# A change to a kernel

A Trainium2 kernel in raw Bass. Each change is traced through the code before it is run; then its result is given, and at the end why.

## The inputs

From the reference program:

~~~python
kernel_name = 'mk_early_fusion_d2_tok_img256_r4_02622d'
~~~

The reference program's inputs, by name, type and shape:

~~~text
x: float32 [8, 3, 64, 64]
txt: float32 [8, 77, 64]
L0_tok_ln1_g: float32 [192]
L0_tok_ln1_b: float32 [192]
L0_tok_W1: float32 [192, 64]
L0_tok_b1: float32 [64]
L0_tok_ln2_g: float32 [64]
L0_tok_ln2_b: float32 [64]
L0_tok_Wp1: float32 [64, 64]
L0_tok_bp1: float32 [64]
L0_tok_lnp_g: float32 [64]
L0_tok_lnp_b: float32 [64]
L0_tok_Wp2: float32 [64, 64]
L0_tok_bp2: float32 [64]
L0_attn_ln_g: float32 [64]
L0_attn_ln_b: float32 [64]
L0_attn_w_qkv: float32 [64, 768]
L0_attn_w_out: float32 [256, 64]
L0_attn_b_out: float32 [64]
L0_attn_res_kernel: float32 [8, 1, 33, 1]
L0_ffn_Wr: float32 [64, 8]
L0_ffn_br: float32 [8]
L0_ffn_ln_g: float32 [8, 64]
L0_ffn_ln_b: float32 [8, 64]
L0_ffn_W1: float32 [8, 64, 256]
L0_ffn_b1: float32 [8, 256]
L0_ffn_W2: float32 [8, 256, 64]
L0_ffn_b2: float32 [8, 64]
L1_attn_e: float32 [4, 512, 64]
L1_attn_p: float32 [512, 64]
L1_attn_ln_scale: float32 [64]
L1_attn_W_q: float32 [8, 64, 64]
L1_attn_W_k: float32 [8, 64, 64]
L1_attn_W_v: float32 [8, 64, 64]
L1_attn_W_o: float32 [64, 512]
L1_attn_gamma: float32 [1, 8, 1, 1]
L1_ffn_sW1: float32 [64, 64]
L1_ffn_sb1: float32 [64]
L1_ffn_sW2: float32 [64, 128]
L1_ffn_sb2: float32 [128]
L1_ffn_sW3: float32 [128, 64]
L1_ffn_sb3: float32 [64]
L1_ffn_eW1: float32 [4, 64, 128]
L1_ffn_eb1: float32 [4, 128]
L1_ffn_eW2: float32 [4, 128, 64]
L1_ffn_eb2: float32 [4, 64]
L1_ffn_eW3: float32 [4, 64, 64]
L1_ffn_eb3: float32 [4, 64]
L1_ffn_gW: float32 [64, 4]
L1_ffn_gb: float32 [4]
~~~

## The kernel

This version passes the check below. Parts that the changes do not touch are left out, as marked.

~~~python
import itertools
from contextlib import ExitStack
import numpy as np
import concourse.bass as bass
from concourse import mybir
F32 = mybir.dt.float32
F32R = mybir.dt.float32r
ALU = mybir.AluOpType
ACT = mybir.ActivationFunctionType
AX = mybir.AxisListType
B = 8
D = 64
# ... lines 13 to 15 left out
N = COPIES * NI + NX
# ... lines 17 to 21 left out
U = NI + NX + 1
UT = U // 2
BP = B // 2
KP = 96
UL = U + KP
H = 8
DH = 32
# ... lines 29 to 31 left out
T0W = (COPIES - 1) * NI + UT + HALO
T1C = (COPIES - 1) * NI + UT - HALO
# ... lines 34 to 38 left out
ITERS = 6
# ... lines 40 to 42 left out
EH = 256
# ... lines 44 to 88 left out
W_P1, W_P2, W_QKV, W_S1, W_S2, W_E1, W_Q, W_K, W_VT, W_OT, W_F1 = (
    0, 64, 128, 1664, 1728, 1856, 2368, 2880, 3392, 3904, 4416)
W_W = 4416 + E0 * EH
QKV = 3 * H * DH
M_VT, M_OT = 0, W_OT - W_VT
X_B1, X_SB2, X_EB1, X_EB2, X_GAM, X_GAR, X_BR, X_GB, X_S3, X_E2, X_E3, X_WO, X_F2, X_B2, X_SB3, X_EB3 = (
    0, 16, 17, 21, 23, 31, 33, 41, 45, 109, 365, 621, 749, 1773, 1777, 1778)
X_RB, X_GW = 1780, 1780 + 2 * E0
X_W = X_GW + 2 * E1
def program(nc, xpatch, txt, w1, ln1, vec, mat, wide, const, taps, out):
    with ExitStack() as ctx:
        def sb(name, shape, dt=F32):
            return ctx.enter_context(nc.sbuf_tensor(name, shape, dt))
        sems = {}
        def sem(name):
            if name not in sems:
                sems[name] = nc.alloc_semaphore(name=name)
            return sems[name]
        def phase_over():
            done = [sems.pop(name) for name in list(sems)]
            nc.clear_and_free_semaphores(done)
            nc.all_engine_barrier()
        PS = ctx.enter_context(nc.psum_tensor("PS", [128, 8, 512], F32))
        CO = sb("CO", [128, C_W])
        VE = sb("VE", [128, V_W])
        MA = sb("MA", [128, W_Q])
        MF = sb("MF", [128, E0 * EH])
        MQ = sb("MQ", [128, 2 * H * D])
        HALVES = (slice(0, D), slice(D, 128))
        WI = sb("WI", [128, X_W])
        ident = CO[:, C_ID:C_ID + 128]
        NG = sb("NG", [128, H + 2])
        FB1 = sb("FB1", [128, 2 * E0])
        WU = sb("WU", [1, 3])
        ZK = sb("ZK", [128, 512], F32R)
        CD = sb("CD", [128, D])
        WV = sb("WV", [128, H * D])
        WQ = sb("WQ", [128, H * D])
        W2 = sb("W2", [128, 2, H, D])
# ... lines 128 to 133 stand in the diff
        AA = sb("AA", [128, B, H, SW])
        first = ExitStack()
        def fs(name, shape, dt=F32):
            return first.enter_context(nc.sbuf_tensor(name, shape, dt))
        TP = fs("TP", [128, H, T0W + N - T1C])
        HU = fs("HU", [128, BP, U])
        XL = fs("XL", [128, BP, U])
        MV = fs("MV", [D, W_F1 - W_VT])
        HX = fs("HX", [128, BP, U])
        XAP = fs("XAP", [128, BP, UL])
        def spin(n, bank=7, low=0):
            for _ in range(n):
                if low:
                    nc.tensor.matmul(PS[low:128, bank, 0:256], ZK[:, 0:128 - low].bitcast(F32), ZK[:, 0:256].bitcast(F32),
                                     start=True, stop=True)
                else:
                    nc.tensor.matmul(PS[:, bank, :], ZK[:, 0:128], ZK[:, :], start=True, stop=True)
        def col(t, c, p=128, n=1):
            return t[0:p, c:c + n]
        def warm(function, n=0):
            nc.scalar.activation(WU[:, n:n + 1], CO[0:1, 0:1], function)
        S = ExitStack()
        def ts(name, shape, dt=F32):
            return S.enter_context(nc.sbuf_tensor(name, shape, dt))
        XA0 = ts("XA0", [128, 512])
        XA1 = ts("XA1", [D, 512])
        XC0 = ts("XC0", [128, 512])
        XC1 = ts("XC1", [D, 512])
        XQ0 = ts("XQ0", [128, 512])
        XQ1 = ts("XQ1", [D, 512])
        G1A = ts("G1A", [128, 2])
        G1B = ts("G1B", [D, 2])
        W1A = ts("W1A", [128, D])
        W1B = ts("W1B", [D, D])
        WCA, WGA, PC1, PG1 = (ts(n, [128, D]) for n in ("WCA", "WGA", "PC1", "PG1"))
        WCB, WGB = (ts(n, [D, D]) for n in ("WCB", "WGB"))
# ... lines 170 to 177 left out
        PL = ts("PL", [128, BP, NL - 1])
# ... lines 179 to 183 left out
        with nc.Block() as block:
            @block.sync
            def _(sp):
# ... lines 187 to 191 left out
                sp.dma_start(MA[:, 0:W_QKV], mat[:, 0:W_QKV]).then_inc(sem("token_mats"), 16)
                sp.dma_start(HU[:, :, NI:NI + NX], txt.rearrange("f (b n) -> f b n", b=BP)).then_inc(sem("text"), 16)
                sp.dma_start(MA[:, W_QKV:W_Q], mat[:, W_QKV:W_Q]).then_inc(sem("mats"), 16)
# ... lines 195 to 208 left out
            def _(act):
# ... lines 210 to 214 left out
                def centred(k, dst, src, rows):
# ... lines 216 to 218 left out
                    nc.scalar.activation(dst[:, :], src, ACT.Identity, bias=MN[0:rows, k:k + 1]).then_inc(sem("w_cent"), 1)
# ... lines 220 to 236 left out
                nc.scalar.copy(CB[:, 0:1], PS[:, 3, 0:1]).then_inc(sem("b1"), 1)
# ... lines 238 to 243 left out
                centred(2, PC1, MA[:, W_P1:W_P1 + D], 128)
                nc.scalar.mul(PG1[:, :], PC1[:, :], VE[:, V_G2:V_G2 + 1]).then_inc(sem("p1_prep"), 1)
                act.wait_ge(sem("bp1_mm"), 1)
                nc.scalar.copy(CB[:, 1:2], PS[:, 6, 0:1]).then_inc(sem("bp1"), 1)
# ... lines 248 to 266 left out
                for n in (1, 0):
                    act.wait_ge(sem("a_inv"), 2 - n)
                    nc.scalar.copy(AW[:, n, 0, :, :], AI[:, n, 0, :].unsqueeze(2).broadcast_to([TA, 6, D])
# ... lines 270 to 274 left out
                for c in range(2):
                    s = slice(2 * c, 2 * c + 2)
                    act.wait_ge(sem("a_norm"), c + 1)
                    nc.scalar.activation(XAP[:, s, 0:U - 1],
# ... lines 279 to 281 left out
                    nc.scalar.activation(XAP[:, s, one + 1:one + 90], PL[:, s, 1:90], ACT.Identity, scale=V3[:, 0:1],
                                         bias=VE[:, V_BA:V_BA + 1])
                    nc.scalar.activation(XAP[:, s, one:one + 1], PL[:, s, 0:1], ACT.Identity, scale=V3[:, 0:1],
# ... lines 285 to 288 left out
            def _(pool):
                nc.gpsimd.memset(ZK[:, :].bitcast(F32), 0.0).then_inc(sem("idle_tile"), 1)
                pool.wait_ge(sem("idle_tile"), 1)
                for k, pad in enumerate((HU[:, :, U - 1:U], XAP[:, :, U - 1:U + 1], XAP[:, :, U + NL:UL], HT[:, :, N:NP],
# ... lines 293 to 300 left out
            def _(pe):
# ... lines 302 to 311 left out
                for o, half in enumerate(HALVES):
                    nc.tensor.matmul(PS[half, 2, 0:HC], WGA[:, :], XC0[:, sides[o]], start=True, stop=False)
                for o, half in enumerate(HALVES):
# ... lines 315 to 317 left out
                for o, half in enumerate(HALVES):
                    nc.tensor.matmul(PS[half, 1, 0:HC], avp[:, 0:D], XQ0[:, sides[o]], start=True, stop=False)
                for o, half in enumerate(HALVES):
# ... lines 321 to 323 left out
                for half in HALVES:
# ... lines 325 to 333 left out
                for half in HALVES:
# ... lines 335 to 339 left out
                for half in HALVES:
# ... lines 341 to 346 left out
                for half in HALVES:
                    last = nc.tensor.matmul(PS[half, 0, 0:HC], MA[half, W_P2:W_P2 + D], TC[half, :], start=True, stop=True)
# ... lines 349 to 381 left out
            def _(dve):
# ... lines 383 to 387 left out
                v.tensor_tensor(XC0[:, :], XA0[:, :], PS[:, 0, :], ALU.subtract).then_inc(sem("p_cent"), 1)
                v.tensor_tensor(XC1[:, :], XA1[:, :], PS[0:D, 0, :], ALU.subtract).then_inc(sem("p_cent"), 1)
                dve.wait_ge(sem("token_mats"), 16)
                v.tensor_reduce(MN[:, 2:3], MA[:, W_P1:W_P1 + D], AX.X, ALU.add, negate=True).then_inc(sem("w_sum"), 1)
# ... lines 392 to 445 left out
        def within(name, rows, n):
            own = flat[0:rows, places[name] - sizes[name]:places[name]]
            return own.rearrange("p (k n) -> p k n", n=n)
# ... lines 449 to 468 left out
        def logits(p, weights, n, bank=LOGITS):
# ... lines 470 to 481 left out
        def roots(dst, src, twice):
            return nc.scalar.activation(dst, src, ACT.Sqrt, scale=1.0 + EPS if twice else 1.0,
                                        bias=col(CO, C_EPS2 if twice else C_EPS, TT))
        def widened(p, n):
            k = slice(p * KT, (p + 1) * KT)
            return nc.scalar.copy(LSW[:, k, :], LST[:, n, k].unsqueeze(2).broadcast_to([TT, KT, D]))
# ... lines 488 to 494 left out
        def high_weights(p, n, bank):
            return nc.scalar.copy(WT[0:2 * n, p, :], PS[0:2 * n, bank, 0:NP])
        def low_weights(p, n, bank):
            return nc.vector.tensor_tensor(WT[32:32 + 2 * n, p, :], PS[0:2 * n, bank, 0:NP], WT[0:2 * n, p, :], ALU.subtract)
        def router_read(dve, tag, bias, n):
# ... lines 500 to 509 left out
            nc.vector.tensor_tensor(RD[:, :, 0:n], L, RM[:, 0, :].unsqueeze(2).broadcast_to([TT, KS, n]), ALU.subtract
                                    ).then_inc(sem(tag + "_sub"), 1)
        def router_dve(dve, tag, n, gates):
# ... lines 513 to 534 left out
            if gates:
# ... lines 536 to 538 left out
                v.tensor_tensor(D_, T, wide(RM[:, 2, :]), ALU.subtract).then_inc(sem(tag + "_gsub"), 1)
# ... lines 540 to 545 left out
        def ranked(dve, tag, pairs, bank, part):
# ... lines 547 to 571 left out
            else:
# ... lines 573 to 575 left out
                step(v.tensor_tensor(apart, O1, O2, ALU.subtract))
                step(v.tensor_tensor(O1, O1, O2, ALU.add))
                step(v.tensor_tensor(top, top, second, ALU.subtract), "_gap")
# ... lines 579 to 609 left out
            nc.vector.reciprocal(LST[:, 0:norms, :], LST[:, 0:norms, :]).then_inc(sem(tag + "_inv"), 1)
            dve.wait_ge(sem(tag + "_inv"), 1)
            dve.wait_ge(sem(tag + "_logit"), BP)
            router_read(dve, router, bias, n)
            for p in range(BP):
                dve.wait_ge(sem(tag + "_spread"), p + 1)
                dve.wait_ge(sem(tag + "_kept"), p + 1)
                normalised(p, 4 + p % 2).then_inc(sem(tag + "_done"), 1)
        S = ExitStack()
        QM = ts("QM", [128, 2, UL])
        KM = ts("KM", [128, 2, UL])
        VU = ts("VU", [128, 3, 2, H * DH])
        M3 = ts("M3", [NL, 2, 4])
        E3 = ts("E3", [NL, H, U])
        Z3 = ts("Z3", [NL, 4, H])
        P3 = ts("P3", [128, 2, H, NL])
        M1 = ts("M1", [UT, 4, 4])
        E1_ = ts("E1_", [UT, H, 2, NL])
        P1 = ts("P1", [UT, 2 * H, NL])
        Z1 = ts("Z1", [UT, 3, 2 * H])
        PT = ts("PT", [128, 2, H, U])
        ST = ts("ST", [128, 2, H, SW])
        NN = ts("NN", [128, H, SW])
        STD = ts("STD", [128, 3 * 8 * KP])
        SA, TD = (STD[0:NL, k * H * SW:(k + 1) * H * SW].rearrange("p (h n) -> p h n", h=H) for k in range(2))
        UU = ts("UU", [128, 2, H, DH])
        OC = ts("OC", [128, 2, N])
        QL = STD[:, :].rearrange("p (s j b n) -> p s j b n", s=3, j=4, b=2)
        DD = ts("DD", [NL, 2, 4, NL])
        EE = ts("EE", [NL, 2, 2 * H, NL])
        MX = ts("MX", [NL, 4, 4])
        ZZ = ts("ZZ", [NL, 2, 3, 2 * H])
        ZR = ts("ZR", [NL, 2, 2 * H])
        CX = ts("CX", [DH, 3])
        CT = ts("CT", [NL, 1])
        CG = ts("CG", [DH, DH])
# ... lines 646 to 651 stand in the diff
        NORMS = 3
        PADS = 6
        STEPS = 2 * ITERS
        heads4 = lambda x: x.rearrange("p (g n) -> p g n", g=4)
        by_row = lambda x: x.rearrange("p (k r) n -> p r k n", k=2)
        SMALL = slice(NL, SW)
        def upto(b, n, k):
            return b * n + k
        def qkv(b):
            return W_QKV + b % 2 * QKV
        def bank(b, x):
            return x + 4 if b == 0 else x
        def value_bank(b):
            return 3 if b else 5
        def quad(b, rows, width):
            return PS[0:rows, bank(b, 0):bank(b, 0) + 4, 0:width]
        with nc.Block() as block:
            @block.tensor
            def _(pe):
                def project(b):
                    if b > 1:
# ... lines 673 to 691 stand in the diff
                        pe.wait_ge(sem("f_pt"), 2)
                    pe.wait_ge(sem("f_q"), upto(b, 1, 1))
                    pe.wait_ge(sem("f_k"), upto(b, 1, 1))
                    pe.wait_ge(sem("f_vu"), upto(b, 1, 1))
                    if b == 0:
                        pe.wait_ge(sem("n_qk"), B)
                    for hh in range(2):
                        for r in range(4):
                            rows = slice(32 * r, 32 * r + 32)
                            last = nc.tensor.matmul(PS[0:NL, bank(b, r), hh * U:(hh + 1) * U], QM[rows, hh, U:U + NL],
                                                    KM[rows, hh, 0:U], start=True, stop=True)
                    last.then_inc(sem("f_s3"), 1)
                def scores1(b):
                    if b:
                        pe.wait_ge(sem("f_e3"), upto(b, 1, 1))
                    else:
                        pe.wait_ge(sem("n_sub"), BP)
                        pe.wait_ge(sem("n_half"), BP)
                    for hh in range(2):
                        for t in range(2):
                            for r in range(4):
                                rows = slice(32 * r, 32 * r + 32)
                                c = (2 * hh + t) * NL
                                last = nc.tensor.matmul(PS[0:UT, r, c:c + NL], QM[rows, hh, t * UT:(t + 1) * UT],
                                                        KM[rows, hh, U:U + NL], start=True, stop=True)
                    last.then_inc(sem("f_s1"), 1)
                def turn3(b, t):
                    if b:
                        pe.wait_ge(sem("f_e1"), upto(b, 2, t + 1))
                    else:
                        pe.wait_ge(sem("f_e3"), 1)
                    for h in range(H):
                        last = nc.tensor.transpose(PS[0:UT, bank(b, 2 * t + h // 4), h % 4 * NL:(h % 4 + 1) * NL],
                                                   E3[:, h, t * UT:(t + 1) * UT], ident[0:NL, 0:NL])
                    last.then_inc(sem("f_t3"), 1)
# ... lines 727 to 741 left out
                def turn1(b):
                    pe.wait_ge(sem("f_p1"), upto(b, 1, 1))
                    pe.wait_ge(sem("f_w0"), upto(b, 1, 1))
                    for h in range(H):
                        for t in range(2):
                            c = h % 2 * U + t * UT
                            last = nc.tensor.transpose(PS[0:NL, h // 2, c:c + UT], P1[:, 2 * h + t, :], ident[0:UT, 0:UT])
# ... lines 749 to 783 left out
                def step(b, it, n):
                    for q in range(2):
                        c0 = NL if n and it == ITERS - 1 else 0
                        if n:
                            pe.wait_ge(sem("f_n"), upto(b, STEPS, 2 * it + q + 1))
                        elif it:
                            pe.wait_ge(sem("f_st"), upto(b, STEPS, 2 * it - 1 + q))
                        else:
                            pe.wait_ge(sem("f_y0"), upto(b, 2, q + 1))
                            if b:
                                pe.wait_ge(sem("f_st"), upto(b - 1, STEPS, STEPS - 1 + q))
# ... lines 795 to 859 left out
                def weights_dropped(k, bank, src):
# ... lines 861 to 863 left out
                    for half in HALVES:
                        last = nc.tensor.matmul(PS[half, bank, :], CD[half, :], src[half, :], start=True, stop=True)
                    last.then_inc(sem("w_mm"), 1)
                def weights_paired():
                    pe.wait_ge(sem("w_kept"), 4)
                    for p in range(H // 2):
                        for half in HALVES:
# ... lines 871 to 877 left out
                def body(b):
                    for k in range(STEPS):
# ... lines 880 to 902 left out
                def proj(p, part):
                    if p:
                        pe.wait_ge(sem("n_qk"), 2 * (p - 1) + part + 1)
                    for j in range(2):
                        for o in range(2):
                            w = qkv(o) + (2 * part + j) * 128
                            last = nc.tensor.matmul(PS[:, PROJ[part], (2 * j + o) * KP:(2 * j + o + 1) * KP], MA[:, w:w + 128],
                                                    XAP[:, p, U:UL], start=True, stop=True)
# ... lines 911 to 945 left out
                scores3(0)
                pe.wait_ge(sem("n_slide"), 2)
                sums(0)
                spin(2, SCORES, 96)
                scores(3)
                sums(1)
                sums(2)
                sums(3)
                spin(2, SCORES, 96)
                scores1(0)
                sums(4)
                turn3(0, 0)
                turn3(0, 1)
                sums(5)
                sums(6)
                weigh(0)
                sums(7)
                turn_weighed(0)
                pe.wait_ge(sem("n_diag"), 1)
                pe.wait_ge(sem("n_ones"), 1)
                nc.tensor.matmul(PS[0:NL, TOPS, 0:DH], ON[:, :], CG[:, :], start=True, stop=True).then_inc(sem("n_tops"), 1)
                start(0)
                for b in range(B):
                    body(b)
                attend(B - 1, 0)
                attend(B - 1, 1)
                pe.wait_ge(sem("d_step"), 1)
                spin(2, NORMS)
                out_proj(B - 1)
                spin(4, NORMS)
                pe.wait_ge(sem("f_res"), upto(B - 1, 3, 3))
                pe.wait_ge(sem("d_done"), BP - 1)
                centre(BP - 1, 0).then_inc(sem("d_centred"), 1)
                pe.wait_ge(sem("d_squared"), BP)
                variances(BP - 1, 1, KT * (BP - 1)).then_inc(sem("d_var"), 1)
# ... lines 981 to 986 stand in the diff
                                  ).then_inc(sem("f_q"), 1)
                def exps3(b, first=0, end=H):
                    act.wait_ge(sem("f_m3"), upto(b, 1, 1))
                    for h in range(first, end):
                        r, hh = h % 4, h // 4
                        last = nc.scalar.activation(E3[:, h, :], PS[0:NL, bank(b, r), hh * U:(hh + 1) * U], ACT.Exp,
                                                    bias=M3[:, hh, r:r + 1], accum_out=Z3[:, 1, h:h + 1])
                    if end == H:
                        last.then_inc(sem("f_e3"), 1)
                def exps1(b, k):
                    act.wait_ge(sem("f_m1x"), upto(b, 2, k + 1))
                    if k == 0:
                        if b:
                            act.wait_ge(sem("f_p1"), upto(b - 1, 1, 1))
                            act.wait_ge(sem("f_z1"), upto(b - 1, 2, 2))
                    for r in (2 * k, 2 * k + 1):
                        for hh in range(2):
                            for t in range(2):
                                h, c = 4 * hh + r, (2 * hh + t) * NL
                                last = nc.scalar.activation(E1_[:, h, t, :], PS[0:UT, r, c:c + NL], ACT.Exp,
                                                            bias=M1[:, r, 2 * hh + t:2 * hh + t + 1],
                                                            accum_out=Z1[:, 0, 2 * h + t:2 * h + t + 1])
                    last.then_inc(sem("f_e1"), 1)
                def turned3(b):
                    for t in range(2):
                        act.wait_ge(sem("f_t3"), upto(b, 2, t + 1))
                        src = PS[0:UT, bank(b, 2 * t):bank(b, 2 * t) + 2, 0:4 * NL]
                        dst = P3[0:UT, t, :, :].rearrange("p (k g) n -> p k (g n)", k=2)
                        nc.scalar.mul(dst, src, CO[0:UT, C_KW + t:C_KW + t + 1]).then_inc(sem("f_p3"), 1)
                def turned1(b):
                    for s in range(2):
                        act.wait_ge(sem("f_t1"), upto(b, 2, s + 1))
                        nc.scalar.copy(PT[0:NL, b % 2, 4 * s:4 * s + 4, :].rearrange("p (k g) n -> p k (g n)", k=2),
                                       PS[0:NL, 2 * s:2 * s + 2, 0:2 * U]).then_inc(sem("f_pt"), 1)
                def attended(b):
# ... lines 1022 to 1024 left out
                    nc.scalar.copy(OC[:, :, :], PS[:, TAIL:TAIL + 2, 0:N]).then_inc(sem("f_oo"), 1)
                def weighed(b):
                    act.wait_ge(sem("f_wt"), upto(b, 1, 1))
                    nc.scalar.copy(WX[:, :, :], PS[:, bank(b, 0), 0:2 * NL].rearrange("p (k n) -> p k n", k=2)
# ... lines 1029 to 1033 left out
                def prepared(e):
                    if e == 0:
                        act.wait_ge(sem("fb1_mm"), 1)
                    if e == 10:
                        act.wait_ge(sem("wvo_mm"), 1)
                        nc.scalar.copy(WV[:, :], PS[:, TAIL + 1, :]).then_inc(sem("wvo"), 1)
                    elif e < E0:
                        own = slice(e * EH, (e + 1) * EH)
                        nc.scalar.mul(MF[:, own], MF[:, own], VE[:, V_FG + e:V_FG + e + 1])
                    elif e == 8:
                        nc.scalar.copy(SEL[:, :], CO[:, C_SEL:C_SEL + E0 * D])
                    else:
                        nc.scalar.mul(CD[:, :], CO[:, C_DROP:C_DROP + D], VE[:, V_LS:V_LS + 1]).then_inc(sem("cd"), 1)
                def opened(b):
                    if b > 1:
                        act.wait_ge(sem("f_u"), upto(b - 2, 1, 1))
                    for q in range(2):
                        act.wait_ge(sem("f_m0"), upto(b, 2, q + 1))
                        both = heads4(PS[0:NL, TAIL + q, 0:4 * SW])
                        nc.scalar.mul(ST[0:NL, b % 2, 4 * q:4 * q + 4, 0:NL], both[:, :, 0:NL], RCK[:, 0:1])
                        nc.scalar.copy(ST[0:NL, b % 2, 4 * q:4 * q + 4, SMALL], both[:, :, SMALL]).then_inc(sem("f_y0"), 1)
                def closed(b):
                    act.wait_ge(sem("f_st"), upto(b, STEPS, STEPS))
                    nc.scalar.mul(UU[0:NL, b % 2, :, :], ST[0:NL, b % 2, :, SMALL], RC[:, 0:1]).then_inc(sem("f_u"), 1)
                def body(b):
                    for it in range(ITERS):
                        c0 = NL if it == ITERS - 1 else 0
                        for q in range(2):
                            if it:
                                act.wait_ge(sem("f_st"), upto(b, STEPS, 2 * it - 1 + q))
                            else:
                                act.wait_ge(sem("f_y0"), upto(b, 2, q + 1))
                                if b:
                                    act.wait_ge(sem("f_td"), upto(b - 1, STEPS, STEPS - 1 + q))
                            nc.scalar.mul(SA[:, 4 * q:4 * q + 4, c0:SW], ST[0:NL, b % 2, 4 * q:4 * q + 4, c0:SW], S_D
                                          ).then_inc(sem("f_sa"), 1)
                        if b and it == 0:
                            closed(b - 1)
                        if b == 0 and it == 0:
                            exps1(0, 1)
                        for k in (2 * it, 2 * it + 1):
                            for piece in PREPARED.get(k, ()) if b == 0 else ():
                                prepared(piece)
                            if b and k == 4:
# ... lines 1078 to 1083 stand in the diff
                            if b == B - 1:
                                for work in NORM.get(k, ()):
                                    work()
                    if b + 1 < B:
                        opened(b + 1)
                        turned1(b + 1)
                def squared():
                    for p in EARLY:
                        act.wait_ge(sem("d_centred"), p + 1)
                        squares(p, p).then_inc(sem("d_squared"), 1)
                    warm(ACT.Sqrt)
                def rooted(pairs, bank):
                    k = slice(pairs[0] * KT, (pairs[-1] + 1) * KT)
                    act.wait_ge(sem("d_var"), pairs[-1] + 1)
                    for n, twice in enumerate((False, True)):
                        roots(LST[:, n, k], PS[0:TT, bank, k], twice).then_inc(sem("d_rooted"), 1)
                def widths():
                    act.wait_ge(sem("d_inv"), 1)
                    for p in EARLY:
                        widened(p, 1).then_inc(sem("d_widened"), 1)
                def weights_kept(k):
                    act.wait_ge(sem("w_mm"), k + 1)
                    if k == 4:
                        last = nc.scalar.mul(MM[:, :], PS[:, TAIL + 1, 0:H // 2 * D], -2.0)
                    else:
                        dst = (WR_[:, :, :, :].rearrange("p w h d -> p (w h d)"), W2[:, 0, :, :].rearrange("p h d -> p (h d)"),
                               W2[:, 1, :, :].rearrange("p h d -> p (h d)"), WQ[:, :])[k]
                        last = nc.scalar.copy(dst, PS[:, TAIL + 1 - k % 2, :])
                    last.then_inc(sem("w_kept"), 1)
                NORM.update({2: (squared,), 6: (lambda: rooted(EARLY, NORMS),), 7: (lambda: weights_kept(0),),
                             8: (lambda: weights_kept(1),), 9: (widths, lambda: weights_kept(2)),
                             10: (lambda: weights_kept(3),), 11: (lambda: weights_kept(4),)})
                def copied(p, part):
                    act.wait_ge(sem("n_proj"), 2 * p + part + 1)
                    src = PS[:, PROJ[part], 0:4 * KP].rearrange("p (j b n) -> p j b n", j=2, b=2)
                    if p == 3:
                        act.wait_ge(sem("n_score"), 1)
                    dst = QL[:, p % 3, 2 * part:2 * part + 2, :, :]
                    if part:
                        nc.scalar.copy(dst, src).then_inc(sem("n_qk"), 1)
                    else:
                        nc.scalar.mul(dst, src, SC).then_inc(sem("n_qk"), 1)
# ... lines 1126 to 1143 left out
                halved(0)
                query(0)
                copied(2, 0)
                other_half(0)
                copied(2, 1)
                halved(1)
                other_half(1)
                copied(3, 0)
                copied(3, 1)
                halved(2)
                other_half(2)
                exps3(0, 0, 4)
                halved(3)
                other_half(3)
                exps3(0, 4, H)
                act.wait_ge(sem("n_pad"), PADS)
                turned3(0)
                weighed(0)
                exps1(0, 0)
                act.wait_ge(sem("n_rck"), 1)
                opened(0)
                for b in range(B):
                    body(b)
                closed(B - 1)
                attended(B - 1)
                act.wait_ge(sem("d_centred"), BP)
                squares(BP - 1, 0).then_inc(sem("d_squared"), 1)
                rooted(LATE, 1)
            @block.gpsimd
            def _(pool):
                def normal1(b):
                    pool.wait_ge(sem("f_z1"), upto(b, 2, 2))
                    pool.wait_ge(sem("f_e10"), upto(b, 1, 1))
                    if b:
                        pool.wait_ge(sem("f_t1"), upto(b - 1, 2, 2))
# ... lines 1179 to 1184 stand in the diff
                        for q in range(2):
                            pool.wait_ge(sem("f_sa"), upto(b, STEPS, 2 * it + q + 1))
                            pool.wait_ge(sem("f_n"), upto(b, STEPS, 2 * it + q + 1))
                            nc.gpsimd.tensor_tensor(TD[:, 4 * q:4 * q + 4, c0:SW], SA[:, 4 * q:4 * q + 4, c0:SW],
# ... lines 1189 to 1194 stand in the diff
                    p, own = i // 2, slice(i % 2 * H, (i % 2 + 1) * H)
                    pool.wait_ge(sem("n_zr"), p + 1)
                    pool.wait_ge(sem("n_e0"), p + 1)
                    nc.gpsimd.tensor_tensor(AA[0:NL, i, :, 0:NL], EE[:, p % 2, own, :],
                                            ZR[:, p % 2, own].unsqueeze(2).broadcast_to([NL, H, NL]),
                                            ALU.mult).then_inc(sem("n_a"), 1)
                nc.gpsimd.tensor_tensor(HX[:, :, :], HX[:, :, :], XL[:, :, :], ALU.add).then_inc(sem("resid"), 1)
                pool.wait_ge(sem("resid"), 1)
                nc.gpsimd.memset(VU[D:128, :, :, :], 0.0).then_inc(sem("n_pad"), 1)
                pool.wait_ge(sem("n_pad"), 1)
                nc.gpsimd.memset(SL[:, :], 0.0).then_inc(sem("n_slide"), 1)
                pool.wait_ge(sem("n_slide"), 1)
                nc.gpsimd.tensor_copy(SL[:, DH - 1:DH], CO[0:NL, C_DV:C_DV + 1]).then_inc(sem("n_slide"), 1)
                nc.gpsimd.memset(ON[:, :], 1.0).then_inc(sem("n_ones"), 1)
                pads = [P3[D:128, :, :, :], ST[D:128, :, :, :], NN[D:128, :, :], PT[D:128, :, :, :], UU[D:128, :, :, :]]
                pool.wait_ge(sem("n_slide"), 2)
                for k, pad in enumerate(pads):
                    nc.gpsimd.memset(pad, 0.0).then_inc(sem("n_pad"), 1)
                    pool.wait_ge(sem("n_pad"), k + 2)
                for i in range(B):
                    normalised(i)
                for b in range(B):
                    body(b)
            @block.vector
            def _(dve):
                v = nc.vector
                def key(b):
                    dve.wait_ge(sem("f_pk"), upto(b, 1, 1))
                    v.tensor_copy(KM[:, :, :], PS[:, bank(b, 2), 0:2 * UL].rearrange("p (j n) -> p j n", j=2)
                                  ).then_inc(sem("f_k"), 1)
                def value(b):
                    dve.wait_ge(sem("f_v"), upto(b, 1, 1))
                    if b == 0:
                        dve.wait_ge(sem("n_pad"), 1)
                    v.tensor_copy(VU[0:UT, b % 3, :, :], PS[0:UT, value_bank(b), :].rearrange("p (t n) -> p t n", t=2)
# ... lines 1230 to 1235 left out
                def top1(b):
                    dve.wait_ge(sem("f_s1"), upto(b, 1, 1))
                    for k in range(2):
                        own = slice(2 * k, 2 * k + 2)
                        v.tensor_reduce(M1[:, own, :], PS[0:UT, own, 0:4 * NL].rearrange("p r (g n) -> p r g n", g=4), AX.X,
# ... lines 1241 to 1271 left out
                def residual(b):
                    own = HX[HALVES[b % 2], b // 2, :]
                    mine = HT[HALVES[b % 2], b // 2, :]
# ... lines 1275 to 1277 left out
                    v.tensor_tensor(mine[:, 0:COPIES * NI].rearrange("p (r n) -> p r n", r=COPIES),
                                    PS[0:D, TAIL, 0:COPIES * NI].rearrange("p (r n) -> p r n", r=COPIES),
                                    own[:, 0:NI].unsqueeze(1).broadcast_to([D, COPIES, NI]), ALU.add
                                    ).then_inc(sem("f_res"), 1)
                    v.tensor_tensor(mine[:, COPIES * NI:N], PS[0:D, TAIL, COPIES * NI:N], own[:, NI:NI + NX],
# ... lines 1283 to 1309 left out
                def body(b):
                    for it in range(ITERS):
                        c0 = NL if it == ITERS - 1 else 0
                        for n in range(2):
                            for q in range(2):
                                own = slice(4 * q, 4 * q + 4)
                                if n == 0:
                                    dve.wait_ge(sem("f_m1"), upto(b, STEPS, 2 * it + q + 1))
                                    v.scalar_tensor_tensor(out=NN[0:NL, own, :], in0=ST[0:NL, b % 2, own, :], scalar=N_S,
                                                           in1=heads4(PS[0:NL, PINV + q, 0:4 * SW]),
                                                           op0=ALU.mult, op1=ALU.add).then_inc(sem("f_n"), 1)
                                    if b and b + 1 < B and it == 4 and q == 0:
                                        total1(b + 1)
                                        inverse1(b + 1)
                                else:
                                    dve.wait_ge(sem("f_m2"), upto(b, STEPS, 2 * it + q + 1))
                                    dve.wait_ge(sem("f_td"), upto(b, STEPS, 2 * it + q + 1))
                                    v.scalar_tensor_tensor(out=ST[0:NL, b % 2, own, c0:SW],
                                                           in0=heads4(PS[0:NL, PINV + q, 0:4 * SW])[:, :, c0:SW],
                                                           scalar=S_M, in1=TD[:, own, c0:SW],
                                                           op0=ALU.mult, op1=ALU.add).then_inc(sem("f_st"), 1)
                            k = 2 * it + n
# ... lines 1332 to 1415 left out
        WT = sb("WT", [128, BP, NP], F32R)
        WG = sb("WG", [128, BP, NP])
# ... lines 1418 to 1422 left out
        S = ExitStack()
        PAIRS = E0 // 2
        STEPS, LAG, HOLD = BP * PAIRS, 2, 4
# ... lines 1426 to 1435 left out
        with nc.Block() as block:
            @block.tensor
            def _(pe):
                def hidden(p, j):
# ... lines 1440 to 1443 left out
                    for o, half in enumerate(HALVES):
# ... lines 1445 to 1449 left out
                def weights(s, t):
                    p, q = divmod(t, PAIRS)
                    need(pe, ("m_wb", t), ("r_high", BP), ("r_low", BP))
                    for o, half in enumerate(HALVES):
# ... lines 1454 to 1458 left out
                def outputs(t, part):
# ... lines 1460 to 1464 left out
                    for k in range(2):
                        for o in range(2):
                            rows = HALVES[(o + part) % 2]
# ... lines 1468 to 1502 left out
                for s in range(STEPS + LAG):
# ... lines 1504 to 1522 left out
                    if s < STEPS:
                        for k in range(2):
                            hidden(s // PAIRS, 4 * (s % PAIRS) + k)
                    if s >= LAG:
# ... lines 1527 to 1534 left out
                        if s < STEPS:
# ... lines 1536 to 1538 left out
                    if s < STEPS:
# ... lines 1540 to 1551 left out
                need(pe, ("f_squared", BP), ("m_wb", STEPS))
                variances(BP - 1, GATE + 1, 0).then_inc(sem("f_var"), 1)
                for p in (2, 3):
                    need(pe, ("f_widened", p + 1), ("m_yw", STEPS))
                    spread(p, 2 + p).then_inc(sem("f_spread"), 1)
            @block.scalar
            def _(act):
# ... lines 1559 to 1572 left out
                for s in range(STEPS):
# ... lines 1574 to 1585 left out
                    if s == LAG - 1:
                        for p in range(BP):
                            need(act, ("r_turned", p + 1), ("clear", 2))
                            nc.scalar.copy(WG[0:E0, p, :], PS[0:E0, 4 + p, 0:NP]).then_inc(sem("r_high"), 1)
# ... lines 1590 to 1596 left out
            def _(dve):
# ... lines 1598 to 1638 left out
                for t in range(STEPS):
# ... lines 1640 to 1649 left out
                    if s == STEPS:
# ... lines 1651 to 1682 left out
        S = ExitStack()
# ... lines 1684 to 1705 left out
        with nc.Block() as block:
            @block.gpsimd
            def _(pool):
                def spread_out(b):
                    i, o = divmod(b, 2)
                    x = XM[HALVES[o], i, :]
                    for k, half in enumerate(HALVES):
# ... lines 1713 to 1716 left out
                def residual(b):
                    i, o = divmod(b, 2)
                    mine, own, other = HT[HALVES[o], i, 0:N], HALVES[o], HALVES[1 - o]
                    need(pool, ("d_acc", b + 1))
                    nc.gpsimd.tensor_tensor(mine, RS[own, :], mine, ALU.add).then_inc(sem("d_own"), 1)
                    pool.wait_ge(sem("d_own"), b + 1)
                    nc.gpsimd.tensor_copy(RU[own, :], RS[other, :]).then_inc(sem("d_turn"), 1)
                    pool.wait_ge(sem("d_turn"), b + 1)
                    nc.gpsimd.tensor_tensor(mine, RU[own, :], mine, ALU.add).then_inc(sem("d_res"), 1)
# ... lines 1726 to 1733 left out
            def _(pe):
                def query(n, s):
# ... lines 1736 to 1739 left out
                    for r, c in diagonal:
                        w = (4 * r + 2 * s + c) * D
                        last = nc.tensor.matmul(PS[HALVES[c], MADE + r, 0:NP], WQ[HALVES[r], w:w + D], XZ[HALVES[r], n, 0:NP],
                                                start=True, stop=True)
                    last.then_inc(sem("d_q"), 1)
                def pairs(n, s):
                    need(pe, ("d_sq", 2 * n + s + 1))
                    for r, c in diagonal:
                        w = (2 * c + s) * D
                        nc.tensor.matmul(PS[HALVES[c], MADE + r, 0:NP], MM[HALVES[r], w:w + D], XZ[HALVES[r], n, 0:NP],
                                         start=True, stop=False, skip_group_check=True)
                    for r, c in diagonal:
                        last = nc.tensor.matmul(PS[HALVES[c], MADE + r, 0:NP], CO[HALVES[r], C_LAST:C_LAST + D], SQ[HALVES[r], s, c, :],
                                                start=False, stop=True, skip_group_check=True)
                    last.then_inc(sem("d_p"), 1)
                def by_token(n, k):
                    need(pe, ("d_ks", n + 1) if k else ("d_pr", 2 * n + 2))
                    for r, c in diagonal:
                        g = (2 * r + c) * D
                        last = nc.tensor.matmul(PS[HALVES[c], MADE + r, :], XZ[HALVES[r], n, g:g + D],
                                                W2[HALVES[r], k, :, :].rearrange("p h d -> p (h d)"), start=True, stop=True)
                    last.then_inc(sem("d_v" if k else "d_k"), 1)
                def rest(n):
                    need(pe, ("d_vm", n + 1))
                    for j in range(2):
                        for c in range(2):
                            last = nc.tensor.matmul(PS[HALVES[c], MADE, 0:4 * D].rearrange("p (k t d) -> p k t d", k=2, t=2),
                                                    ZT[HALVES[c], n, 32 - 32 * j:96 - 32 * j], W2[HALVES[c], :, 2 * c + j:H:4, :],
                                                    start=j == 0, stop=j == 1, skip_group_check=True)
                    last.then_inc(sem("d_l"), 1)
                def scores(b, m):
                    if m == 0:
                        need(pe, ("d_pr", 2 * b + 2))
                    for t in range(2 if m < LAST else 1):
                        need(pe, ("d_cl", clamps(b, m - 1) + 2 * t + 2 if m else 18 * b - (2 if t else 0)))
                        if m < LAST:
                            for r, c in diagonal:
                                g = (2 * t + c) * D
                                last = nc.tensor.matmul(PS[HALVES[c], 1 + 2 * t + r, 0:NP], XZ[HALVES[r], b, g:g + D],
                                                        PR[HALVES[r], b % 2, m, :], start=True, stop=True)
                        else:
                            for j in range(2):
                                for r, c in diagonal:
                                    last = nc.tensor.matmul(PS[HALVES[c], 1 + r, 0:NP], ZT[HALVES[r], b, 32 - 32 * j:96 - 32 * j],
                                                            PR[HALVES[r], b % 2, 2 * c + j, :], start=j == 0, stop=j == 1,
                                                            skip_group_check=True)
                        last.then_inc(sem("d_s"), 1)
                def weigh(b, m):
# ... lines 1788 to 1792 left out
                    for k in range(2 if m < LAST else 1):
                        need(pe, ("d_e", 10 * b + 2 * m + (k + 1 if m < LAST else 2)))
                        h = (m + 4 * k) * D
                        for r, t in diagonal:
                            last = nc.tensor.matmul(PS[HALVES[t], ACC[r], 0:NP],
                                                    VM[HALVES[r], b % 2, t, h:h + D] if m < LAST else VR[HALVES[r], b % 2, t, :],
                                                    EX[HALVES[r], n, k, t, :], start=m == k == 0, stop=m == LAST,
# ... lines 1800 to 1832 left out
            def _(act):
# ... lines 1834 to 1840 left out
                def values(n):
                    need(act, ("d_v", n + 1), ("d_pv", UNITS * (n - 1)))
                    nc.scalar.copy(VM[:, n % 2, :, :], PS[:, MADE:MADE + 2, :]).then_inc(sem("d_vm"), 1)
                def rest(n):
                    need(act, ("d_l", n + 1), ("d_lk", n), ("d_pv", UNITS * (n - 1)))
                    nc.scalar.activation(LS[:, :], PS[:, MADE, 0:2 * D], ACT.Square).then_inc(sem("d_ls"), 1)
                    nc.scalar.copy(VR[:, n % 2, :, :], PS[:, MADE, 2 * D:4 * D].rearrange("p (t d) -> p t d", t=2)
# ... lines 1848 to 1886 left out
                own, other = HALVES[(B - 1) % 2], HALVES[B % 2]
                nc.scalar.copy(RU[own, :], RS[other, :]).then_inc(sem("d_turn"), 1)
            @block.vector
            def _(dve):
# ... lines 1891 to 1945 left out
                mine = HT[HALVES[o], i, 0:N]
                need(dve, ("d_acc", B))
                v.tensor_tensor(mine, RS[HALVES[o], :], mine, ALU.add).then_inc(sem("d_own"), 1)
                need(dve, ("d_own", B), ("d_turn", B))
                v.tensor_tensor(mine, RU[HALVES[o], :], mine, ALU.add).then_inc(sem("d_res"), 1)
# ... lines 1951 to 1953 left out
        S = ExitStack()
# ... lines 1955 to 1982 left out
        with nc.Block() as block:
# ... lines 1984 to 2005 left out
            def _(pe):
# ... lines 2007 to 2015 left out
                def first(p, e):
# ... lines 2017 to 2019 left out
                    for o, half in enumerate(HALVES):
                        w = W_E1 + e * 128
                        last = nc.tensor.matmul(PS[:, bank + o, 0:NP], MA[half, w:w + 128], XM[half, p, :], start=True, stop=True)
                    last.then_inc(sem("g_full"), 1)
                def shared1(p):
                    bank = room("shared1", p)
                    for half in HALVES:
                        last = nc.tensor.matmul(PS[half, bank, 0:NP], MA[half, W_S1:W_S1 + D], XM[half, p, :],
                                                start=True, stop=True)
                    last.then_inc(sem("g_full"), 1)
                def shared2(p):
                    need(pe, emptied("shared1", p))
                    bank = room("shared2", p)
                    for o, half in enumerate(HALVES):
                        last = nc.tensor.matmul(PS[:, bank + o, 0:NP], MA[half, W_S2:W_S2 + 128], S1[half, p, :],
# ... lines 2035 to 2117 left out
            def _(act):
# ... lines 2119 to 2132 left out
                def gate(p, q):
# ... lines 2134 to 2137 left out
                    nc.scalar.copy(GB[:, p % 2, q, :, :], PS[:, bank:bank + 2, 0:NP]).then_inc(sem("g_act"), 1)
                def final(p):
                    need(act, filled("final", p))
                    bank = banks("final", p)
                    nc.scalar.copy(OS[:, p, :, :, :], PS[0:TT, bank:bank + 2, 0:NT * D].rearrange("p b (t d) -> p b t d", t=NT)
# ... lines 2143 to 2174 left out
                for k in range(2):
                    need(act, filled("turn", k))
                    for m in range(2):
                        high_weights(2 * k + m, E1, banks("turn", k) + m).then_inc(sem("k_high"), 1)
# ... lines 2179 to 2188 left out
            def _(dve):
# ... lines 2190 to 2211 left out
                def turn(k):
                    bank = banks("turn", k)
                    for m in range(2):
                        need(dve, ("k_high", 2 * k + m + 1))
                        last = low_weights(2 * k + m, E1, bank + m)
# ... lines 2217 to 2238 left out
def kernel(**inputs):
# ... lines 2240 to 2261 left out
    band = np.zeros((2 * UT, H, N), np.float32)
# ... lines 2263 to 2267 left out
    taps[:UT] = np.concatenate([band[:UT, :, :T0W], band[UT:, :, T1C:]], 2)
# ... lines 2269 to 2292 left out
~~~

## The check

Each version is built for the chip and then run in the instruction-level simulator with its race detector on. The run must end, and the outputs must be finite and agree with the reference within bounds. A version can fail by a data race, a semaphore race, a deadlock, NaN or inf, wrong values, a read of memory that it has not written, or a refusal by the build. The simulator fills memory that was never written with NaN and refuses most reads of bytes that still belong to an earlier tile. The race detector takes semaphore waits and drains, with what follows from them, as order. Queue order serves between TensorE's matmuls and transposes, except in the row-tile case below; on another engine it does not order a compute instruction's write after an earlier compute instruction's read, whatever the distance. It also counts as data races, when nothing orders them, two engines on one PSUM bank and 32-partition quadrant, reads included; two matmuls from different row tiles of one tiling mode into one bank and quadrant; and two Pool instructions in which different Q7 cores both read or both write the same 16 partitions, the cores being counted from each operand's start partition. A wait on an engine's compute instruction covers its earlier compute instructions. Most reads of SBUF or PSUM bytes last written under another tensor's name are refused, padding included.

## Change 1, to the kernel above

~~~diff
--- before.py
+++ after.py
@@ -128,6 +128,8 @@
         WR_ = sb("WTURN", [128, 2, H // 2, D])
         MM = sb("MM", [128, H // 2 * D])
         SEL = sb("SEL", [128, E0 * D], F32R)
+        WQH = sb("WQH", [128, QKV], F32R)
+        WQL = sb("WQL", [128, QKV], F32R)
         RC = sb("RC", [NL, 1])
         RCK = sb("RCK", [NL, 1])
         HT = sb("HT", [128, B // 2, NP])
@@ -646,6 +648,7 @@
         ON = ts("ON", [DH, NL])
         SL = ts("SL", [NL, 2 * DH - 1])
         WX = ts("WX", [128, 2, NL])
+        XS = ts("XS", [128, UL], F32R)
         SCORES, PROJ, PINV, TAIL = 0, (4, 7), 4, 6
         rows = HU[:, :, :].rearrange("p b n -> p (b n)")[:, 0:2 * EH]
         SUMS, TOPS = 3, 4
@@ -673,19 +676,30 @@
                         pe.wait_ge(sem("f_pt"), upto(b - 1, 2, 2))
                     elif b:
                         pe.wait_ge(sem("f_e1"), 2)
+                    if b > 1:
+                        pe.wait_ge(sem("f_xl"), b - 1)
                     for j in range(4):
-                        last = nc.tensor.matmul(PS[:, bank(b, 1 + j // 2), (j % 2) * UL:(j % 2 + 1) * UL],
-                                                MA[:, qkv(b) + j * 128:qkv(b) + (j + 1) * 128], XAP[:, b // 2, :],
-                                                start=True, stop=True)
+                        dst = PS[:, bank(b, 1 + j // 2), (j % 2) * UL:(j % 2 + 1) * UL]
+                        if b > 1:
+                            nc.tensor.matmul(dst, WQH[:, j * 128:(j + 1) * 128], XS[:, :], start=True, stop=False)
+                            last = nc.tensor.matmul(dst, WQL[:, j * 128:(j + 1) * 128], XS[:, :], start=False, stop=True)
+                        else:
+                            last = nc.tensor.matmul(dst, MA[:, qkv(b) + j * 128:qkv(b) + (j + 1) * 128], XAP[:, b // 2, :],
+                                                    start=True, stop=True)
                         if j % 2:
                             last.then_inc(sem("f_pk" if j == 3 else "f_pq"), 1)
                 def values(b):
                     if b == 0:
                         pe.wait_ge(sem("f_q"), 1)
                     for t in range(2):
-                        last = nc.tensor.matmul(PS[0:UT, value_bank(b), t * 256:(t + 1) * 256],
-                                                XAP[:, b // 2, t * UT:(t + 1) * UT],
-                                                MA[:, qkv(b) + 512:qkv(b) + 768], start=True, stop=True)
+                        dst = PS[0:UT, value_bank(b), t * 256:(t + 1) * 256]
+                        if b > 1:
+                            x = XS[:, t * UT:(t + 1) * UT]
+                            nc.tensor.matmul(dst, x, WQH[:, 512:768], start=True, stop=False)
+                            last = nc.tensor.matmul(dst, x, WQL[:, 512:768], start=False, stop=True)
+                        else:
+                            last = nc.tensor.matmul(dst, XAP[:, b // 2, t * UT:(t + 1) * UT],
+                                                    MA[:, qkv(b) + 512:qkv(b) + 768], start=True, stop=True)
                     last.then_inc(sem("f_v"), 1)
                 def scores3(b):
                     if b == 1:
@@ -981,6 +995,10 @@
                 spin(6, NORMS)
             @block.scalar
             def _(act):
+                def high(b):
+                    if b > 2:
+                        act.wait_ge(sem("f_v"), upto(b - 1, 1, 1))
+                    nc.scalar.copy(XS[HALVES[b % 2], :], XAP[HALVES[b % 2], b // 2, :]).then_inc(sem("f_xh"), 1)
                 def query(b):
                     act.wait_ge(sem("f_pq"), upto(b, 1, 1))
                     nc.scalar.mul(QM[:, :, :], PS[:, bank(b, 1), 0:2 * UL].rearrange("p (j n) -> p j n", j=2), SC
@@ -1078,6 +1096,8 @@
                                 attended(b - 1)
                             if b == 0 and k == 3:
                                 turned1(0)
+                            if k == 5 and b + 2 < B:
+                                high(b + 2)
                             front = FRONT if b else FIRST
                             if b + 1 < B and k in front:
                                 front[k](b + 1)
@@ -1179,6 +1199,19 @@
                     nc.gpsimd.tensor_tensor(P1[:, :, :], E1_[:, :, :, :].rearrange("p h t n -> p (h t) n"),
                                             Z1[:, 2, :].unsqueeze(2).broadcast_to([UT, 2 * H, NL]),
                                             ALU.mult).then_inc(sem("f_p1"), 1)
+                def own_weights(o):
+                    return MA[HALVES[o], W_QKV + o * QKV:W_QKV + (o + 1) * QKV]
+                def high_weights(o):
+                    nc.gpsimd.tensor_copy(WQH[HALVES[o], :], own_weights(o)).then_inc(sem("f_wh"), 1)
+                    pool.wait_ge(sem("f_wh"), o + 1)
+                def low_weights(o):
+                    nc.gpsimd.tensor_tensor(WQL[HALVES[o], :], own_weights(o), WQH[HALVES[o], :], ALU.subtract).then_inc(sem("f_wl"), 1)
+                    pool.wait_ge(sem("f_wl"), o + 1)
+                def low(b):
+                    own, other = HALVES[b % 2], HALVES[1 - b % 2]
+                    pool.wait_ge(sem("f_xh"), b - 1)
+                    nc.gpsimd.tensor_tensor(XS[other, :], XAP[own, b // 2, :], XS[own, :], ALU.subtract).then_inc(sem("f_xl"), 1)
+                    pool.wait_ge(sem("f_xl"), b - 1)
                 def body(b):
                     for it in range(ITERS):
                         c0 = NL if it == ITERS - 1 else 0
@@ -1189,6 +1222,12 @@
                                                     NN[0:NL, 4 * q:4 * q + 4, c0:SW], ALU.subtract).then_inc(sem("f_td"), 1)
                         if b == 0 and it == 0:
                             normal1(0)
+                        if b == 0 and it in (1, 2):
+                            high_weights(it - 1)
+                        if b == 0 and it in (3, 5):
+                            low_weights(it // 4)
+                        if b + 2 < B and it == (5 if b == 0 else 3):
+                            low(b + 2)
                         if b + 1 < B and it == 4:
                             normal1(b + 1)
                 def normalised(i):
~~~

### Trace

1. The diff, hunk by hunk.
- New persistent SBUF tensors `WQH`, `WQL` [128, QKV = 3·8·32 = 768], F32R.
- New `XS` [128, UL], F32R, in the attention scope.
- `project(b)`, b > 1: waits `f_xl >= b-1`; each j becomes two matmuls, `WQH` then `WQL` stationary, `XS` moving, same banks.
- `values(b)`, b > 1: two matmuls per t, `XS` columns stationary, `WQH`/`WQL[:, 512:768]` moving, into `PS[0:UT, 3, ...]`.
- ScalarE `high(b)`: copies `XAP[HALVES[b % 2], b // 2, :]` into the same half of `XS`; waits `f_v`, increments `f_xh`.
- ScalarE `body(b)` calls `high(b + 2)` at k == 5.
- Pool `high_weights`, `low_weights`, `low`, with semaphores `f_wh`, `f_wl`, `f_xl`.
- Pool `body(b)` calls these at it = 1, 2, 3, 5 for b = 0, and `low(b + 2)` at it = 5 or 3.

2. Counts. `high` is called for b = 2..7, so `f_xh` is b-1 after `high(b)`; `low(b)` waits `f_xh >= b - 1`: 1 for b = 2, 6 for b = 7. `f_xl` is b-1 after `low(b)`, which is the value `project(b)` waits for. `low_weights(it // 4)` gives o = 0 at it = 3 and o = 1 at it = 5. Each semaphore has one producer, and Pool waits on its own increments after each step. The counts agree on every trip.

3. First reads. `WQH` halves are written at it = 1, 2 of Pool `body(0)`, each followed by a wait on `f_wh`. `WQL` halves are written at it = 3, 5, each followed by a wait on `f_wl`. At it = 5 `low_weights(1)` precedes `low(2)` in the code. TensorE first reads them in `project(2)` behind `pe.wait_ge(sem("f_xl"), b - 1)`. `XS`: `high(b)` writes the own half and `low(b)` the other, so all 128 × UL elements are written under the name `XS` before `project(2)`. The source columns of `XAP`, pads included, are those the old matmul read as `XAP[:, b // 2, :]`. No unwritten byte is read.

4. Does `high(b)` overwrite `XS` while TensorE still reads it? For b = 3, `act.wait_ge(sem("f_v"), upto(b - 1, 1, 1))` is `f_v >= 3`, the increment on the last matmul of `values(2)`. The Trainium skill (PSUM — Partial Sum Buffer) states that matmuls start and complete in program order. `values` has no `f_xl` wait, so it depends on following `project(b)` in the TensorE `body`; those lines are left out. Given that order, the wait covers both readers. `low(3)` waits `f_xh >= 2` and inherits the same order. The half that `high(3)` writes (64:128) was written by `low(2)`, which lies behind the chain `f_xl` → `project(2)` → `f_v`.

5. Deadlock? `project(2)` falls in TensorE `body(1)` and needs `low(2)` from Pool `body(0)`, it = 5, which needs `high(2)` from ScalarE `body(0)`, k = 5, where no wait is taken. `high(3)` stands at k = 5 of ScalarE `body(1)` and needs `values(2)`. If `values(2)` sat after a TensorE step that needs the `f_sa` increments of it = 3, which ScalarE issues after k = 5, a cycle would form. Its position and `FRONT` are left out. The printed lines show no cycle.

6. Values. With h, l the high and low parts, partitions of the own half hold x_h and the other half x_l = x − x_h. The product is (WQH+WQL)[own]ᵀ·x_h + (WQH+WQL)[other]ᵀ·x_l. Here (WQH+WQL)[half o] = `MA[HALVES[o], W_QKV + o * QKV : ...]`, with W_QKV = 128 and 128 + 2·768 = 1664 = W_S1. The old matmul contracted all 128 partitions of `XAP` against `qkv(b)`, which selects one sample only if the block for o is zero outside half o. The sum equals Wᵀx when both diagonal blocks hold the same weight; the host lines that fill `mat` are left out. x_l is small in either case, so a large error is not indicated.

7. PSUM groups. j = 0 and j = 1 share a bank. The group of j = 0 is closed by its `start=False, stop=True` matmul before j = 1 issues `start=True`, which clears bits and leaves data. The two t groups of `values` follow the same sequence. The increments `f_pq`, `f_pk`, `f_v` sit on the second matmul of the last group, so readers remain behind all writes.

8. Pool cores in the weight steps. `high_weights(o)` and `low_weights(o)` have every operand starting at partition 64·o, and a wait follows each. The next Pool instruction, a `TD` subtraction on partitions from 0, therefore starts after completion. The instruction before is the `TD` subtraction for q = 1, with no Pool wait on `f_td` printed. Before `high_weights(1)` and `low_weights(1)` that pair needs the look given in step 9.

9. The neighbours on Pool. The check counts two Pool instructions in which different Q7 cores, counted from each operand's start partition, both read or both write the same 16 partitions. The Trainium skill (GPSIMD Engine Reference) warns that consecutive Pool instructions are no barrier between cores. The `TD` instruction reads `SA[:, ...]` and `NN[0:NL, ...]` and writes `TD`, all from partition 0 over NL partitions. The slices `PL[:, s, 1:90]` with `PL` of width NL − 1, together with KP = 96, put NL near 91, above 64. So core 4 reads and writes partitions 64..79.
- `high_weights(1)` at it = 2 reads `MA` and writes `WQH` from partition 64, which counts as core 0 on partitions 64..79. It directly follows the `TD` instruction of it = 2, q = 1 and takes no wait before it.
- `low(3)` at b = 1, it = 3 reads `XAP[64:128]` and `XS[64:128]` with core 0. Its only prior wait, `f_xh >= 2`, comes from `high(3)` at ScalarE k = 5, before it = 3, so it cannot cover the `TD` instruction of it = 3.
- `low(2)` writes `XS[64:128]` with core 0, after `low_weights(1)` and its wait.
The tensors differ (`TD`, `SA`, `NN` against `MA`, `WQH`, `XS`). The rule as worded speaks of partitions, not bytes. The passing `normal1` and `normalised` start at partition 0 and keep the native core mapping, so they do not meet it against each other or against the `TD` instructions. In the later block, Pool `residual` puts a wait after each half-offset instruction. No printed line orders the `TD` instruction before `high_weights(1)`.

10. Legality and space. Growth is 2·3072 bytes plus 4·UL bytes per partition; the total cannot be formed from the printed lines. `low` has both inputs starting in the same half, with only the output shifted. F32R outputs from ScalarE already exist (`SEL`, `WT`). On Pool writing F32R, on mixing an F32 and an F32R input, and on a float32r stationary operand of UT columns, the Trainium skill does not say. A build refusal remains possible but is not shown.

11. Weighing. Counts, first writes and PSUM groups close on the printed lines; `XS` reuse closes given the left-out order named in step 4. The open fault is in step 9: `high_weights(1)` at b = 0, it = 2 uses partitions 64..79 from core 0 directly after an unwaited `TD` instruction that uses them from core 4, on every schedule. It comes before `low_weights(1)` and `low(3)`, which repeat it. The doubt is whether the detector limits the rule to shared bytes, in which case the version could pass; a refusal over space or float32r ranks below. The forecast is a data race between Pool instructions.

Verdict before the run: it fails with a data race (chance of passing: 36 in 100).

### Result

The version failed with a data race.

~~~text
RaceCondition: Serialization hazard (Pool instruction with Q7 core 4 reading SBUF partitions 64-79 then Pool instruction with Q7 core 0 reading SBUF partitions 64-79): the earlier instruction is Pool instruction #38 and engine Pool is only synchronized with Pool instructions through #36 when the current instruction issues; two Q7 cores both reading, or both writing, the same 16 SBUF partitions at the same time can corrupt data and hang the Pool engine (seen on trn2 hardware). Make the Pool engine wait for the earlier instruction's completion before it issues the current one.
Earlier instruction:
I-3670 :  PL TensorTensor wait:S[f_n]>=6 out=[dt.float32@STD_set+1476:[[2304, 91], [1, 492]]] in=[dt.float32@STD_set+492:[[2304, 91], [1, 492]], dt.float32@NN_set+492:[[984, 91], [1, 492]]] op=AluOpType.subtract  update:S[f_td]++1
Current instruction:
I-3671 :  PL TensorCopy out=[dt.float32r@WQH_set+49152:[[768, 64], [1, 768]]] in=[dt.float32@MA_set+152448:[[2368, 64], [1, 768]]]  update:S[f_wh]++1
~~~

## Trying a fix

Step 9 found it: #38 is the `TD` subtraction (core 4, `STD`, `NN`); the current `TensorCopy` is `high_weights(1)` (core 0, `WQH`, `MA`). Pool must wait on `f_td` first. `low_weights(1)` and every `low(b)` from b = 3 have the same slip; waits in `body` serve all.

~~~diff
--- before.py
+++ after.py
@@ -1223,4 +1223,6 @@
                         if b == 0 and it == 0:
                             normal1(0)
+                        if b + 2 < B and it in ((2, 5) if b == 0 else (3,)):
+                            pool.wait_ge(sem("f_td"), upto(b, STEPS, 2 * it + 2))
                         if b == 0 and it in (1, 2):
                             high_weights(it - 1)
~~~

After q = 1 of step `it`, exactly `STEPS * b + 2 * it + 2` increments of `f_td` have been issued, all by Pool, so the wait is met without another engine. It covers the reads and writes of `TD` before each shifted instruction; the waits on `f_wh`, `f_wl` and `f_xl` cover the other side. What remains is what the race hid: a cycle through `high(3)` and the left-out place of `values(2)`, or wrong values. Both rank lower. Chance of passing: 78 in 100.

The patched version passed the check.

The pass confirms that no race and no other failure remained for the check; the patched version was not run on a chip. The patch cures the fault: each added wait stands before an instruction whose Q7 cores are shifted against those of the `TD` subtraction. The overlap of those two instructions is given up, while the whole change is kept. The waits at `low_weights(1)` and at each `low(b)` from b = 3 were not tested alone.

## Why change 1 failed

The check's rule, repeated in the message, asks for a completion wait between two Pool instructions in which different Q7 cores both read, or both write, the same 16 partitions. Before the change, the `TD` subtractions, `normal1` and `normalised` all started at partition 0, and the memsets from partition 64 stood between waits on `resid`, `n_slide` and `n_pad`. The message reports the hazard as seen on trn2 hardware; this kernel was not run on a chip.

The trace in hindsight. Step 9 decided it. Its list of repeats stops at `low(3)`: the later calls repeat it too, those for even b through the write of `XS[64:128]`, since their reads start at partition 0. One side remark does not hold and another is not borne out by the printed lines; neither bears on the verdict. Step 8 says that the next Pool instruction after each weight step is a `TD` subtraction, but after `low_weights(1)` at it = 5 it is `low(2)`, behind that step's wait. Step 9 says that the later `residual` waits after each half-offset instruction, but its printed lines show a wait after only the first two of its three. NL = 91 was an inference from `PL[:, s, 1:90]` and KP; the message confirms it. The doubt in step 11 is settled: the rule goes by partitions, not shared bytes. The patched version's pass settles, for the check, the build, space and float32r doubts of step 10, the deadlock question of step 5 and the values of step 6. Steps 4, 5 and 6 rested in part on left-out lines.

To carry over. When a Pool instruction is added, count the Q7 cores of each operand from that operand's start partition. Where it and another Pool instruction both read, or both write, the same 16 partitions from different cores, check that Pool waits for the earlier one's completion before it issues the later one, even where the tensors differ. Do this for the instructions before the added one and for those after it. Compare inputs with inputs and output with output, since either alone can shift the cores.
